# A change to a kernel

A Trainium2 kernel in raw Bass. Each change is traced through the code before it is run; then its result is given, and at the end why.

## The inputs

From the reference program:

~~~python
kernel_name = 'mk_adaln_attn_ffn_d1_seqx_r4_e42df1'
~~~

The reference program's inputs, by name, type and shape:

~~~text
x: float32 [32, 64, 1024]
itok_B_0_15: int32 [32]
itok_B_1_14: int32 [32]
L0_cond_weights: float32 [16, 64, 64]
L0_attn_Wq: float32 [1024, 1024]
L0_attn_Wk: float32 [1024, 1024]
L0_attn_Wv: float32 [1024, 1024]
L0_attn_Wo: float32 [1024, 1024]
L0_cond2_weight: float32 [16, 1024, 1024]
L0_ffn_gate_w: float32 [1025, 3]
L0_ffn_gate_b: float32 [3]
L0_ffn_w1: float32 [3, 1024, 1024]
L0_ffn_b1: float32 [3, 1024]
L0_ffn_w2: float32 [3, 1024, 1024]
L0_ffn_b2: float32 [3, 1024]
~~~

## The kernel

This version passes the check below. Parts that the changes do not touch are left out, as marked.

~~~python
from contextlib import ExitStack
import numpy as np
import concourse.bass as bass
from concourse import mybir
F32 = mybir.dt.float32
F32R = mybir.dt.float32r
I32 = mybir.dt.int32
ALU = mybir.AluOpType
ACT = mybir.ActivationFunctionType
AX = mybir.AxisListType
P = 128
B, T, D = 32, 64, 1024
HEADS, DH = 16, 64
NE = 3
BT = 512
BB = BT // T
NBLK = B * T // BT
NC = D // P
NP = BT // P
# ... lines 20 to 37 stand in the diff
USE_IT = tuple(u + NF // 2 + NC // 2 for u in USE_SLABS)
R_SHIFT, R_PICK, R_COEF, R_STEPS = 9, 21, 33, 44
SPAN0 = 4
C_ID, C_TWO, C_SEL, C_MASK, C_ROT, C_ONE, C_EIGHT, C_FROM, C_TO = 0, 128, 192, 320, 448, 512, 516, 520, 528
C_END = C_TO + BB
def shape_constants():
# ... lines 44 to 52 left out
    plus, minus = np.cos(angle) + np.sin(angle), np.cos(angle) - np.sin(angle)
    c[:, C_ROT:C_ROT + T] = np.concatenate([plus, minus, plus, minus])
    c[:, C_ONE] = 1.0
    c[:, C_EIGHT:C_EIGHT + 4] = tok[:, None] % 4 == np.arange(4)[None, :]
    c[:, C_FROM:C_FROM + BB] = BB - np.arange(BB)
# ... lines 58 to 64 stand in the diff
        snap = (lambda v: v) if fixed else eng.snap
        self.i, self.last = i, last
        self.pos = snap(i * POS_ALL + POS_IT)
        self.fills = [snap(i * FILLS + FILLS0[s]) for s in (0, 3)]
        self.use = [snap(i * USE_IT[j] + USE0[j]) for j in range(2)]
        self.batch = snap(i * BB)
        self.slab = snap(i * NC + NC)
        self.act = snap(i * (NE * NC))
        self.f0 = POS_FLAST if last else POS_F
        self.fuse = (0, 0) if last else USE_SLABS
    def filled(self, off):
        return self.fills[off % RING == 3] + (off // RING + 1)
def build(nc, x_pairs, x_cols, ids_mix, ids_adapter, mix_w, wq, wk, wv, wo, adapter_w, gate_w,
          gate_last, gate_b, w1, b1, w2, b2, consts, out):
    ctx = ExitStack()
    with ctx:
        def sb(name, shape, dt=F32):
            return ctx.enter_context(nc.sbuf_tensor(name, shape, dt))
        def sem(name):
            return ctx.enter_context(nc.semaphore(name))
# ... lines 85 to 90 stand in the diff
        ot_hi = sb("ot_hi", [P, NC, BT], F32R)
        ot_lo = sb("ot_lo", [P, NC, BT], F32R)
        yy = sb("yy", [P, NC, BB, 2, T], F32R)
        xT = sb("xT", [P, NC, BT])
        scratch = sb("scratch", [P, 4 * D])
        x_nat = scratch[:, :].rearrange("p (n d) -> p n d", n=NP)
# ... lines 97 to 104 left out
        mix = qk_land[:, 1].rearrange("p c h u i -> p (c h u i)")[:, 0:NP * P].rearrange("p (n k) -> p n k", n=NP)
# ... lines 106 to 126 left out
        idm = sb("idm", [1, B], I32)
        ida = sb("ida", [1, B], I32)
# ... lines 129 to 146 left out
        banks = ctx.enter_context(nc.psum_tensor("banks", [P, 8, 512], F32))
        GB = [0, 1]
# ... lines 149 to 155 stand in the diff
            return banks[:, pair[0]:pair[1] + 1, :].rearrange("p a (n h t) -> p (a n) h t", n=2, h=2)
# ... lines 157 to 166 stand in the diff
        w_lo = sem("w_lo")
        x_hi, x_lo = sem("x_hi"), sem("x_lo")
        mixw_hi, mixw_lo = sem("mixw_hi"), sem("mixw_lo")
        gwr_hi, gwr_lo = sem("gwr_hi"), sem("gwr_lo")
        mixed = sem("mixed")
        h_hi, h_lo = sem("h_hi"), sem("h_lo")
        gemm_done = sem("gemm_done")
        drained = [sem("drained0"), sem("drained1")]
# ... lines 175 to 180 left out
        pv_done, o_hi, o_lo = sem("pv_done"), sem("o_hi"), sem("o_lo")
        x1_hi, x1_lo = sem("x1_hi"), sem("x1_lo")
        y_copied, abs_summed = sem("y_copied"), sem("abs_summed")
        yt_done, y_hi, y_lo = sem("yt_done"), sem("y_hi"), sem("y_lo")
        lt_done, lt_copied = sem("lt_done"), sem("lt_copied")
        router_mm, router_exp, picked_mm = sem("router_mm"), sem("router_exp"), sem("picked_mm")
        r_step = sem("r_step")
        coef_ready, coef_spread = sem("coef_ready"), sem("coef_spread")
        spans_ready = sem("spans_ready")
        act_scaled, act_hi, act_lo = sem("act_scaled"), sem("act_hi"), sem("act_lo")
        bias_added = sem("bias_added")
        out_stored = [sem("out_stored0"), sem("out_stored1")]
# ... lines 193 to 198 stand in the diff
            first = eng.value_load(spans[0:1, 0, bass.ds(e, 1)], min_val=0, max_val=BB - SPAN0)
            size = eng.value_load(spans[0:1, 1, bass.ds(e, 1)], min_val=SPAN0, max_val=BB)
# ... lines 201 to 205 left out
        def _(sp):
            def fill(pos, s, src):
                sp.wait_ge(w_hi, pos + 1)
                sp.wait_ge(w_lo, pos + 1)
                sp.dma_start(raw[:, s, :], src).then_inc(raw_ready[s], 16)
# ... lines 211 to 230 stand in the diff
            sp.dma_start(gw_last[:, :], gate_last.to_broadcast((P, NE))).then_inc(const_landed, 16)
            sp.dma_start(gb[:, :], gate_b.to_broadcast((P, NE))).then_inc(const_landed, 16)
            sp.dma_start(b1_t[:, :, :], b1).then_inc(const_landed, 16)
            sp.dma_start(b2_t[:, :, :], b2).then_inc(const_landed, 16)
            with sp.Fori(0, NC) as m:
                for j in range(2):
                    sp.wait_ge(w_hi, m * SLAB0 + (j + 1))
                    if j == 1:
# ... lines 239 to 252 stand in the diff
                k = Counts(sp, i, last)
                if not last:
# ... lines 255 to 271 stand in the diff
                            for s in range(RING):
                                fill(k.pos + (g * RING + (k.f0 + (e * 2 + j) * NC + s)), s,
                                     w[g * RING + (e * NC + s), :, :])
                if not last:
                    with sp.If(i < NBLK - 2):
                        sp.wait_ge(act_lo, k.act + NE * NC)
# ... lines 278 to 291 stand in the diff
                even, odd = qk_land[:, j, :, :, 0, :], qk_land[:, j, :, :, 1, :]
                pool.wait_ge(qk_landed[j], slab * 16 + 16)
                pool.wait_ge(w_hi, pos + 1)
# ... lines 295 to 318 left out
            def iteration(i, last):
                k = Counts(pool, i, last)
# ... lines 321 to 327 stand in the diff
                    softmax(k.slab + (NC - 1))
                    zero_mix()
                for n in range(NC):
                    use = k.fuse[n % 2] + NF // 2 - NC // 2 + n // 2
                    done = k.use[n % 2] + (use + 2)
                    if not last:
                        done = pool.snap(done)
# ... lines 335 to 347 left out
        def _(pe):
# ... lines 349 to 352 left out
            def wait_piece(pos):
                pe.wait_ge(w_hi, pos + (1 + RING))
                pe.wait_ge(w_lo, pos + (1 + RING))
# ... lines 356 to 361 left out
            def chunks(s, bank, src, cs, ready=None, span=(0, BB)):
# ... lines 363 to 365 left out
                for c in cs:
                    if ready is not None:
                        ready_hi, ready_lo, base = ready
                        pe.wait_ge(ready_hi, base + (c + 1))
                        pe.wait_ge(ready_lo, base + (c + 1))
                    w = slice(c * P, c * P + P)
                    hi, lo = moving(src, c, span)
                    mm = three(dst, w_hi_t[:, s, w], w_lo_t[:, s, w], hi, lo, c == 0, c == NC - 1)
                return mm
            def gemm(pos, s, bank, use, src, ready=None, n=1, span=(0, BB)):
# ... lines 376 to 387 stand in the diff
                    for p in range(NP):
                        w = slice(p * P, p * P + P)
# ... lines 390 to 395 stand in the diff
                pe.wait_ge(v_lo, slab + 1)
                for h in range(2):
                    for p in range(NP):
                        mm = pe.transpose(banks[:, TB[h], p * P:p * P + P], probs[:, h, p, :], ident)
                    mm.then_inc(pt_done, 1)
            def outputs(slab, pair):
# ... lines 402 to 409 left out
            def turn_values(copied):
                pe.wait_ge(drained[0], copied)
                for p in range(NP):
                    w = slice(p * P, p * P + P)
                    mm = pe.transpose(banks[:, TB[0], w], vT[:, w], ident)
                mm.then_inc(vt_done, 1)
            def scores(slab):
                pe.wait_ge(qk_hi, slab * 2 + 2)
                pe.wait_ge(qk_lo, slab * 2 + 2)
                for p in range(NP):
                    for h in range(2):
                        w, r = slice(p * P, p * P + P), slice(h * DH, h * DH + DH)
# ... lines 422 to 443 stand in the diff
                    wait_turned(k, b - 1)
                for c in range(NC):
                    mm = pe.matmul(banks[:, TB[1], c * T:c * T + T], y_nat[:, c * P:c * P + P],
                                   cst[:, C_TWO:C_TWO + T], start=True, stop=True)
                mm.then_inc(yt_done, 1)
            def wait_turned(k, b):
# ... lines 450 to 460 stand in the diff
                    turn_probs(m - 1)
                gemm(pos + 2, 2, 0, m * 2 + 1, "ha", n=2)
                if not first:
# ... lines 464 to 469 stand in the diff
            pe.wait_ge(gwr_lo, 1)
            plain_slab(0, True)
            with pe.Fori(1, NC) as m:
                plain_slab(m, False)
            for n in range(2):
                wait_piece(POS_O0 + n)
                pe.wait_ge(drained[n], USE_SLABS[n] + 1)
                chunks(n, GB[n], "ot", range(NC - 1), (o_hi, o_lo, 0) if n == 0 else None)
            turn_probs(NC - 1)
# ... lines 479 to 513 stand in the diff
            def expert_piece(k, f, g, ready=None, span=(0, BB)):
                src = "ha" if f // NC % 2 else "yy"
                gemm(k.pos + (g * RING + (k.f0 + f)), f % RING, f % 2,
                     k.use[f % 2] + (g * 2 + (k.fuse[f % 2] + f // 2)), src, ready, 1, span)
# ... lines 518 to 523 stand in the diff
                for c in range(NC):
                    for u in range(2):
                        mm = pe.matmul(dst, gw_two[:, c, :], yy[:, c, :, u, :],
                                       start=(c == 0 and u == 0), stop=(c == NC - 1 and u == 1))
                mm.then_inc(lt_done, 1)
                expert_piece(k, 0, 0)
                pe.wait_ge(abs_summed, k.batch + BB)
# ... lines 531 to 575 left out
                    for_span(pe, k, e, pieces)
# ... lines 577 to 595 stand in the diff
        @block.scalar
        def _(act):
            def copy(dst, src):
                return act.activation(dst, src, ACT.Copy)
            def split(pos, s, filled, n=1):
                act.wait_ge(raw_ready[s], filled * 16)
                if not (isinstance(pos, int) and pos < RING):
# ... lines 603 to 616 stand in the diff
                act.wait_ge(drained[j], rotated)
                copy(qk_hi_t[:, j, :], rot[:, j, :]).then_inc(qk_hi, 1)
            def exp(slab):
                act.wait_ge(sm_shift, slab + 1)
                act.activation(probs, probs, ACT.Exp).then_inc(sm_exp, 1)
            def probs_hi(slab):
                for h in range(2):
                    act.wait_ge(pt_done, slab * 2 + (h + 1))
                    copy(pt_hi_t[:, h, :], banks[:, TB[h], :]).then_inc(pt_hi, 1)
            def copy_values(done):
                act.wait_ge(gemm_done, done)
                copy(vT, banks[:, GB[0], :]).then_inc(drained[0], 1)
            def values_hi(slab):
                act.wait_ge(vt_done, slab + 1)
                copy(v_hi_t[:, :, :].rearrange("p n k -> p (n k)"), banks[:, TB[0], :]).then_inc(v_hi, 1)
            def out_hi(slab, m, pair):
                act.wait_ge(pv_done, slab + 1)
                for h in range(2):
                    r = slice(h * DH, h * DH + DH)
                    ins = copy(ot_hi[r, m, :].rearrange("p (n t) -> p n t", n=NP), o_banks(pair)[r, :, h, :])
                ins.then_inc(o_hi, 1)
# ... lines 638 to 646 stand in the diff
                yt = banks[:, TB[1], :].rearrange("p (c t) -> p c t", c=NC)
                copy(yy[:, :, b, 0, :], yt).then_inc(y_hi, 1)
                for u, t in enumerate((slice(VISION, T), slice(0, VISION))):
                    ins = act.activation(junk[:, :, t], yt[:, :, t], ACT.Abs, accum_out=abs_sum_t[:, u, b:b + 1])
                ins.then_inc(abs_summed, 1)
            act.sem_inc(w_hi, RING)
            def plain_slab(m, first):
# ... lines 654 to 662 left out
                if not first:
                    out_hi(m - 1, m - 1, YB)
# ... lines 665 to 673 stand in the diff
            plain_slab(0, True)
# ... lines 675 to 693 stand in the diff
                    split(k.pos + (g * RING + off), off % RING, k.filled(off) + g)
                def activate(e, f, g, func):
                    act.wait_ge(gemm_done, k.pos + (g * RING + (k.f0 + f + 1)))
                    act.activation(act_t[:, f % 2, :], banks[:, GB[f % 2], :], func,
                                   bias=b1_t[:, e, bass.ds(g * RING + f % NC, 1)])\
                        .then_inc(drained[f % 2], 1)
                def scaled_hi(e, m, g):
# ... lines 701 to 707 stand in the diff
                act.wait_ge(lt_done, k.i + 1)
                copy(l_two[:, :], banks[0:8, YB[0], :]).then_inc(lt_copied, 1)
# ... lines 710 to 742 left out
            def iteration(i, last):
                k = Counts(act, i, last)
# ... lines 745 to 768 stand in the diff
                            rotated_hi(slab, 0, k.use[0] + (2 * m + 2))
                        elif piece == "k":
                            ahead(off)
                            rotated_hi(slab, 1, k.use[1] + (m + 2))
# ... lines 773 to 801 stand in the diff
        @block.vector
        def _(dve):
            def minus(dst, src, hi):
                return dve.tensor_tensor(dst, src, hi.bitcast(F32), ALU.subtract)
            def lo_piece(pos, s, n=1):
                dve.wait_ge(w_hi, pos + (1 + RING))
                minus(w_lo_t[:, s, :], raw[:, s, :], w_hi_t[:, s, :]).then_inc(w_lo, n)
# ... lines 809 to 812 left out
            def split_x(blk):
                for p in range(NP):
                    w = slice(p * P, p * P + P)
                    dve.wait_ge(x_hi, blk * NP + (p + 1))
                    minus(ha_lo[:, :, w], x_nat[:, p, :].rearrange("p (c d) -> p c d", c=NC),
# ... lines 818 to 825 stand in the diff
                dve.wait_ge(gemm_done, done)
                dve.tensor_tensor(rot[:, j, :].rearrange("p (b t) -> p b t", b=BB),
                                  banks[:, GB[j], :].rearrange("p (b t) -> p b t", b=BB), rot_f, ALU.mult)\
                    .then_inc(drained[j], 1)
            def rotated_lo(slab, j, rotated):
                dve.wait_ge(qk_hi, slab * 2 + (j + 1))
                dve.wait_ge(drained[j], rotated)
                minus(qk_lo_t[:, j, :], rot[:, j, :], qk_hi_t[:, j, :]).then_inc(qk_lo, 1)
# ... lines 834 to 842 left out
            def softmax_sum(slab):
                dve.wait_ge(sm_exp, slab + 1)
                dve.tensor_reduce(row_sum[:, :], pr, AX.X, ALU.add).then_inc(sm_sum, 1)
                dve.wait_ge(sm_sum, slab + 1)
                dve.reciprocal(row_inv[:, :], row_sum[:, :]).then_inc(sm_inv, 1)
            def probs_lo(slab):
                for h in range(2):
                    dve.wait_ge(pt_hi, slab * 2 + (h + 1))
                    minus(pt_lo_t[:, h, :], banks[:, TB[h], :], pt_hi_t[:, h, :]).then_inc(pt_lo, 1)
            def values_lo(slab):
                dve.wait_ge(v_hi, slab + 1)
                minus(v_lo_t[:, :, :].rearrange("p n k -> p (n k)"), banks[:, TB[0], :],
                      v_hi_t[:, :, :].rearrange("p n k -> p (n k)")).then_inc(v_lo, 1)
            def out_lo(slab, m, pair):
                dve.wait_ge(o_hi, slab + 1)
                for h in range(2):
                    r = slice(h * DH, h * DH + DH)
                    ins = minus(ot_lo[r, m, :].rearrange("p (n t) -> p n t", n=NP), o_banks(pair)[r, :, h, :],
                                ot_hi[r, m, :].rearrange("p (n t) -> p n t", n=NP))
                ins.then_inc(o_lo, 1)
            def turned_y(k, b):
                dve.wait_ge(y_hi, k.batch + (b + 1))
                dve.wait_ge(abs_summed, k.batch + (b + 1))
                minus(yy[:, :, b, 1, :], banks[:, TB[1], :].rearrange("p (c t) -> p c t", c=NC),
                      yy[:, :, b, 0, :]).then_inc(y_lo, 1)
# ... lines 868 to 953 left out
            def plain_slab(m, first):
# ... lines 955 to 966 left out
                lo_piece(m * SLAB0 + (SLAB0 + 1), 1)
# ... lines 968 to 976 stand in the diff
            plain_slab(0, True)
            with dve.Fori(1, NC) as m:
                plain_slab(m, False)
            softmax_sum(NC - 1)
# ... lines 981 to 1001 stand in the diff
                    lo_piece(k.pos + (g * RING + off), off % RING)
                def scale(e, f, g=0):
                    if e * NC + f % NC > 1:
                        dve.wait_ge(act_lo, k.act + (g * RING + (e * NC + f % NC - 1)))
                    dve.wait_ge(drained[f % 2], k.use[f % 2] + (g * 2 + (k.fuse[f % 2] + f // 2 + 2)))
# ... lines 1007 to 1071 left out
            def iteration(i, last):
                k = Counts(dve, i, last)
# ... lines 1074 to 1091 stand in the diff
                                softmax_sum(slab - 1)
                            rotate(0, k.pos + (off + 1))
                            rotated_lo(slab, 0, k.use[0] + (2 * m + 2))
                        elif piece == "k":
                            rotate(1, k.pos + (off + 1))
# ... lines 1097 to 1119 stand in the diff
def kernel(**inputs):
    import concourse.bacc as _bacc
# ... lines 1122 to 1156 left out
~~~

## The check

Each version is built for the chip and then run in the instruction-level simulator with its race detector on. The run must end, and the outputs must be finite and agree with the reference within bounds. A version can fail by a data race, a semaphore race, a deadlock, NaN or inf, wrong values, a read of memory that it has not written, or a refusal by the build. The simulator fills memory that was never written with NaN and refuses most reads of bytes that still belong to an earlier tile.

## Change 1, to the kernel above

~~~diff
--- before.py
+++ after.py
@@ -20,18 +20,25 @@
 RING = 4
 GC = 8
 VISION = int(T * 0.3)
+WARM = 13
 WOVEN = ["q", 0, 1, "k", 2, 3, "v", 4, 5, 6, 7]
 NW = len(WOVEN)
-LAST = ["q", 0, 1, "k", 2, 3, 4, 5, 6, 7, "v"]
+NWOVEN = 6
+PLAIN = ["q", "k", "v"]
+FIRST = BB - NWOVEN
+WO = [("o", 0), ("o", 1)]
+for _c in range(NC):
+    WO += [(b, _c) for b in range(FIRST)] + ([("o", _c + 2)] if _c + 2 < NC else [])
+NWO = len(WO)
 SLAB0 = RING
 POS_O0 = NC * SLAB0
-POS_IT = POS_O0 + NC
+POS_IT = POS_O0 + NWO
 NF = NE * 2 * NC
-POS_F = NC * NW
-POS_FLAST = BB * NC
+POS_F = NWOVEN * NW + (NC - NWOVEN) * len(PLAIN)
+POS_FLAST = NWOVEN * NC
 POS_O = POS_F + NF
-POS_ALL = POS_O + NC
-FILLS0 = (NC + NC // RING,) * 3 + (NC // RING,)
+POS_ALL = POS_O + NWO
+FILLS0 = (NC + NWO // RING,) * 3 + (NWO // RING,)
 FILLS = POS_ALL // RING
 USE_SLABS = (2 * NC, NC)
 USE0 = tuple(u + NC // 2 for u in USE_SLABS)
@@ -58,7 +65,9 @@
     c[:, C_TO:C_TO + BB] = 1 + np.arange(BB)
     return c
 def order(m):
-    return WOVEN if m < NC - 1 else LAST
+    return WOVEN if m < NWOVEN else PLAIN
+def slab_pos(m):
+    return min(m, NWOVEN) * NW + max(m - NWOVEN, 0) * len(PLAIN)
 class Counts:
     def __init__(self, eng, i, last):
         fixed = isinstance(i, int)
@@ -85,6 +94,7 @@
         raw = sb("raw", [P, RING, D])
         w_hi_t = sb("w_hi_t", [P, RING, D], F32R)
         w_lo_t = sb("w_lo_t", [P, RING, D], F32R)
+        warm = raw[:, RING - 1, 0:BT]
         qk_land = sb("qk_land", [P, 2, NC, 2, 2, 32])
         ha_hi = sb("ha_hi", [P, NC, BT], F32R)
         ha_lo = sb("ha_lo", [P, NC, BT], F32R)
@@ -149,7 +159,7 @@
         YB = [2, 3]
         TB = [4, 5]
         SB = [6, 7]
-        MB = TB + SB
+        MB = GB + [TB[0], YB[1]]
         CB = [SB[0], SB[1], YB[0]]
         ident = cst[:, C_ID:C_ID + P]
         def o_banks(pair):
@@ -157,10 +167,11 @@
         const_landed = sem("const_landed")
         ids_landed = sem("ids_landed")
         mix_zeroed = sem("mix_zeroed")
+        warm_zeroed = sem("warm_zeroed")
         gw_zeroed = sem("gw_zeroed")
         raw_ready = [sem(f"raw_ready{s}") for s in range(RING)]
         qk_landed = [sem("q_landed"), sem("k_landed")]
-        x_landed = sem("x_landed")
+        x_landed = [sem("x_landed0"), sem("x_landed1")]
         mix_landed = sem("mix_landed")
         xT_landed = [sem("xT_landed0"), sem("xT_landed1")]
         w_hi = sem("w_hi")
@@ -193,6 +204,15 @@
         block = ctx.enter_context(nc.Block())
         N_CONST = 7
         HC = NC // 2
+        def load_mix(eng, blk, zeroed):
+            eng.wait_ge(mix_zeroed, zeroed)
+            for b in range(BB):
+                a = eng.value_load(idm[0:1, bass.ds(blk * BB + b, 1)], min_val=0, max_val=15)
+                h = b % 2
+                eng.dma_start(mix[h * T:h * T + T, b // 2, h * T:h * T + T], mix_w[a, :, :])\
+                   .then_inc(mix_landed, 16)
+        def out_banks(m):
+            return YB if m >= NWOVEN else SB
         def adapter_banks(k, b):
             return ((YB, SB)[b % 2], 2) if k.last else (YB, 1)
         def for_span(eng, k, e, body):
@@ -211,20 +231,17 @@
             def land(m, js=(0, 1)):
                 for j, w in [(j, (wq, wk)[j]) for j in js]:
                     sp.dma_start(qk_land[:, j], w[m, :, :]).then_inc(qk_landed[j], 16)
-            def load_mix(blk, zeroed):
-                sp.wait_ge(mix_zeroed, zeroed)
-                for b in range(BB):
-                    a = sp.value_load(idm[0:1, bass.ds(blk * BB + b, 1)], min_val=0, max_val=15)
-                    h = b % 2
-                    sp.dma_start(mix[h * T:h * T + T, b // 2, h * T:h * T + T], mix_w[a, :, :])\
-                      .then_inc(mix_landed, 16)
+            def load_tokens(blk):
+                for h in range(2):
+                    p = slice(h * NP // 2, (h + 1) * NP // 2)
+                    sp.dma_start(x_nat[:, p, :], x_pairs[blk, :, p, :]).then_inc(x_landed[h], 16)
             def load_x(blk, zeroed):
-                sp.dma_start(x_nat, x_pairs[blk, :, :, :]).then_inc(x_landed, 16)
-                load_mix(blk, zeroed)
+                load_tokens(blk)
+                load_mix(sp, blk, zeroed)
             sp.dma_start(idm[:, :], ids_mix).then_inc(ids_landed, 16)
-            sp.dma_start(x_nat, x_pairs[0, :, :, :]).then_inc(x_landed, 16)
+            load_tokens(0)
             sp.wait_ge(ids_landed, 16)
-            load_mix(0, 1)
+            load_mix(sp, 0, 1)
             sp.dma_start(ida[:, :], ids_adapter).then_inc(const_landed, 16)
             sp.dma_start(cst[:, :], consts).then_inc(const_landed, 16)
             sp.dma_start(gw[:, :, :], gate_w).then_inc(const_landed, 16)
@@ -239,14 +256,18 @@
                         sp.wait_ge(mixw_lo, 1)
                     land(m, (j,))
                 fill(m * SLAB0 + 2, 2, wv[m, :, :])
-            for n in range(6):
-                fill(POS_O0 + n, n % RING, wo[n, :, :])
+            def fill_wo(pos0, js, blk):
+                ids = [sp.value_load(ida[0:1, bass.ds(blk * BB + b, 1)], min_val=0, max_val=15)
+                       for b in range(FIRST)]
+                for j in js:
+                    b, c = WO[j]
+                    fill(pos0 + j, j % RING, wo[c, :, :] if b == "o" else adapter_w[ids[b] * NC + c, :, :])
+            sp.wait_ge(const_landed, 16 * N_CONST)
+            fill_wo(POS_O0, range(6), 0)
             sp.wait_ge(pt_done, 2 * NC)
             sp.wait_ge(vt_done, NC)
             load_x(1, 2)
-            for n in range(6, NC):
-                fill(POS_O0 + n, n % RING, wo[n, :, :])
-            sp.wait_ge(const_landed, 16 * N_CONST)
+            fill_wo(POS_O0, range(6, NWO), 0)
             def iteration(i, last):
                 if not last:
                     mixw = sp.snap(i + 2)
@@ -255,17 +276,26 @@
                     land(0, (0,))
                     sp.wait_ge(mixw_lo, mixw)
                     land(0, (1,))
-                for b in range(BB):
-                    a = sp.value_load(ida[0:1, bass.ds(i * BB + b, 1)], min_val=0, max_val=15)
-                    for w, piece in enumerate(range(NC) if last else order(b)):
-                        off = b * (NC if last else NW) + w
-                        if piece == "v":
-                            fill(k.pos + off, off % RING, wv[b, :, :])
-                            if b < NC - 1:
-                                sp.wait_ge(w_hi, k.pos + (b * NW + WOVEN.index("k") + 1 + RING))
-                                land(b + 1)
-                        elif isinstance(piece, int):
-                            fill(k.pos + off, off % RING, adapter_w[a * NC + piece, :, :])
+                def adapters(b):
+                    return sp.value_load(ida[0:1, bass.ds(i * BB + b, 1)], min_val=0, max_val=15) * NC
+                if last:
+                    for b in range(FIRST, BB):
+                        a = adapters(b)
+                        for c in range(NC):
+                            off = (b - FIRST) * NC + c
+                            fill(k.pos + off, off % RING, adapter_w[a + c, :, :])
+                else:
+                    for m in range(NC):
+                        a = adapters(m + FIRST) if m < NWOVEN else None
+                        for w, piece in enumerate(order(m)):
+                            off = slab_pos(m) + w
+                            if piece == "v":
+                                fill(k.pos + off, off % RING, wv[m, :, :])
+                                if m < NC - 1:
+                                    sp.wait_ge(w_hi, k.pos + (slab_pos(m) + order(m).index("k") + 1 + RING))
+                                    land(m + 1)
+                            elif isinstance(piece, int):
+                                fill(k.pos + off, off % RING, adapter_w[a + piece, :, :])
                 for e in range(NE):
                     for j, w in enumerate((w1, w2)):
                         with sp.Fori(0, NC // RING) as g:
@@ -278,14 +308,14 @@
                         blk = nc.s_assert_within(i + 2, 2, NBLK - 1, skip_runtime_bounds_check_because=
                                                  "the branch is taken only where i + 2 is a block")
                         load_x(blk, i + 3)
-                    for n in range(NC):
-                        fill(k.pos + (POS_O + n), n % RING, wo[n, :, :])
+                    fill_wo(k.pos + POS_O, range(NWO), i + 1)
             with sp.Fori(0, NBLK - 1) as i:
                 iteration(i, False)
             iteration(NBLK - 1, True)
         @block.gpsimd
         def _(pool):
             pool.memset(mix, 0.0).then_inc(mix_zeroed, 1)
+            pool.memset(warm, 0.0).then_inc(warm_zeroed, 1)
             pool.memset(gw_two[:, :, :].bitcast(F32), 0.0).then_inc(gw_zeroed, 1)
             def take(j, slab, pos, s):
                 r = raw[:, s, :].rearrange("p (c h u i) -> p c h u i", c=NC, h=2, u=2)
@@ -321,7 +351,7 @@
                 if not last:
                     for m in range(NC):
                         for j, what in enumerate("qk"):
-                            off = m * NW + order(m).index(what)
+                            off = slab_pos(m) + order(m).index(what)
                             take(j, k.slab + m, k.pos + off, off % RING)
                         if m > 0:
                             softmax(k.slab + (m - 1))
@@ -376,12 +406,12 @@
                 wait_piece(pos)
                 pe.wait_ge(drained[bank], use + 1)
                 chunks(s, GB[bank], src, range(NC), ready, span).then_inc(gemm_done, n)
-            def mix_tokens(blk):
+            def mix_tokens(blk, cs=range(NC)):
                 pe.wait_ge(mixw_hi, blk + 1)
                 pe.wait_ge(mixw_lo, blk + 1)
                 pe.wait_ge(x_hi, blk * NP + NP)
                 pe.wait_ge(x_lo, blk * NP + NP)
-                for c in range(NC):
+                for c in cs:
                     if c >= len(MB):
                         pe.wait_ge(h_hi, blk * NC + (c - 3))
                         pe.wait_ge(h_lo, blk * NC + (c - 3))
@@ -390,6 +420,9 @@
                         mm = three(banks[:, MB[c % 4], w], ha_hi[:, c, w], ha_lo[:, c, w],
                                    mix_hi[:, p, :], mix_lo[:, p, :], True, True)
                     mm.then_inc(mixed, 1)
+            def mix_left(base):
+                pe.wait_ge(h_hi, base + 6)
+                pe.wait_ge(h_lo, base + 6)
             def turn_probs(slab):
                 pe.wait_ge(sm_probs, slab + 1)
                 pe.wait_ge(v_hi, slab + 1)
@@ -422,22 +455,23 @@
                         mm = three(banks[:, SB[h], w], qk_hi_t[r, 0, w], qk_lo_t[r, 0, w],
                                    qk_hi_t[r, 1, w], qk_lo_t[r, 1, w], True, True)
                 mm.then_inc(score_done, 1)
-            def adapter_piece(k, b, c, off):
-                wait_piece(k.pos + off)
+            def adapter_piece(pos, s, batch, b, c, pair):
+                wait_piece(pos)
                 if b == 0:
-                    pe.wait_ge(x1_hi, k.batch + (c + 1))
-                    pe.wait_ge(x1_lo, k.batch + (c + 1))
-                pair, lag = adapter_banks(k, b)
-                if c == 0 and b >= lag:
-                    pe.wait_ge(y_copied, k.batch + (b - lag + 1))
+                    pe.wait_ge(x1_hi, batch + (c + 1))
+                    pe.wait_ge(x1_lo, batch + (c + 1))
                 still = yy[:, c, b, :, :].rearrange("p u t -> p (u t)")
                 for half in range(2):
                     w = slice(half * 512, half * 512 + 512)
-                    pe.matmul(banks[:, pair[half], :], still, w_hi_t[:, off % RING, w],
-                              start=(c == 0), stop=False)
-                    mm = pe.matmul(banks[:, pair[half], :], still, w_lo_t[:, off % RING, w],
+                    pe.matmul(banks[:, pair[half], :], still, w_hi_t[:, s, w], start=(c == 0), stop=False)
+                    mm = pe.matmul(banks[:, pair[half], :], still, w_lo_t[:, s, w],
                                    start=False, stop=(c == NC - 1))
                 mm.then_inc(gemm_done, 1)
+            def next_adapter(k, b, c, off):
+                pair, lag = adapter_banks(k, b)
+                if c == 0:
+                    pe.wait_ge(y_copied, k.batch + (b - lag + 1))
+                adapter_piece(k.pos + off, off % RING, k.batch, b, c, pair)
             def turn_y(k, b):
                 pe.wait_ge(y_copied, k.batch + (b + 1))
                 if b > 0:
@@ -450,11 +484,18 @@
                 pe.wait_ge(y_hi, k.batch + (b + 1))
                 pe.wait_ge(y_lo, k.batch + (b + 1))
                 pe.wait_ge(abs_summed, k.batch + (b + 1))
-            def project(pos0, use, n, ready=None):
-                gemm(pos0 + n, n % RING, n % 2, use[n % 2] + n // 2, "ot", ready)
+            def project(pos0, use, batch, js):
+                for j in js:
+                    b, c = WO[j]
+                    if b == "o":
+                        gemm(pos0 + j, j % RING, c % 2, use[c % 2] + c // 2, "ot")
+                    else:
+                        adapter_piece(pos0 + j, j % RING, batch, b, c, (YB, SB)[b])
             ones = cst[:, C_ONE:C_ONE + 1].to_broadcast((P, P))
             def plain_slab(m, first):
                 pos = m * SLAB0
+                if first:
+                    mix_left(0)
                 gemm(pos, 0, 0, m * 2, "ha", (h_hi, h_lo, 0) if first else None)
                 gemm(pos + 1, 1, 1, m, "ha")
                 if not first:
@@ -464,6 +505,9 @@
                     outputs(m - 1, YB)
                 turn_values(m * 2 + 3)
                 scores(m)
+            pe.wait_ge(warm_zeroed, 1)
+            for _ in range(WARM):
+                pe.matmul(banks[:, GB[0], :], warm[:, 0:P], warm, start=True, stop=True)
             mix_tokens(0)
             pe.wait_ge(const_landed, 16 * N_CONST)
             pe.wait_ge(gwr_hi, 1)
@@ -479,35 +523,38 @@
             outputs(NC - 1, YB)
             for n in range(2):
                 chunks(n, GB[n], "ot", [NC - 1], (o_hi, o_lo, 0)).then_inc(gemm_done, 1)
-            for n in range(2, NC):
-                project(POS_O0, USE_SLABS, n)
+            project(POS_O0, USE_SLABS, 0, range(2, NWO))
             def woven_slab(k, m):
                 slab = k.slab + m
                 for w, piece in enumerate(order(m)):
-                    off = m * NW + w
+                    off = slab_pos(m) + w
                     if piece == "q":
+                        if m == 0:
+                            mix_left(k.batch + NC)
                         gemm(k.pos + off, off % RING, 0, k.use[0] + 2 * m, "ha",
                              (h_hi, h_lo, k.batch + NC) if m == 0 else None)
                     elif piece == "k":
                         gemm(k.pos + off, off % RING, 1, k.use[1] + m, "ha")
                         if m > 0:
-                            if m > 1:
-                                wait_turned(k, m - 2)
+                            wait_turned(k, min(m, BB - 1))
                             turn_probs(slab - 1)
                     elif piece == "v":
                         gemm(k.pos + off, off % RING, 0, k.use[0] + (2 * m + 1), "ha")
+                        if m == NWOVEN:
+                            pe.wait_ge(y_copied, k.batch + BB)
                         if m > 0:
-                            outputs(slab - 1, SB)
-                        if m == NC - 1:
-                            turn_y(k, m)
+                            outputs(slab - 1, out_banks(m))
+                        if m == NWOVEN:
+                            turn_y(k, BB - 1)
+                        if m >= NWOVEN:
                             turn_values(k.use[0] + (2 * m + 3))
                     else:
-                        adapter_piece(k, m, piece, off)
-                        if piece == 4 and m < NC - 1:
+                        next_adapter(k, m + FIRST, piece, off)
+                        if piece == 4:
                             turn_values(k.use[0] + (2 * m + 3))
                         if piece == 5 and m > 0:
-                            turn_y(k, m - 1)
-                if m > 0:
+                            turn_y(k, m + FIRST - 1)
+                if 0 < m < NWOVEN:
                     pe.wait_ge(o_hi, slab)
                     pe.wait_ge(o_lo, slab)
                 scores(slab)
@@ -518,6 +565,9 @@
             def experts(k):
                 if k.last:
                     turn_y(k, BB - 1)
+                else:
+                    pe.wait_ge(o_hi, k.slab + (NC - 1))
+                    pe.wait_ge(o_lo, k.slab + (NC - 1))
                 pe.wait_ge(y_hi, k.batch + BB)
                 pe.wait_ge(y_lo, k.batch + BB)
                 dst = banks[0:GC, YB[0], :].rearrange("p (b t) -> p b t", b=BB)
@@ -577,19 +627,26 @@
             def iteration(i, last):
                 k = Counts(pe, i, last)
                 if last:
-                    for b in range(BB):
+                    turn_y(k, 0)
+                    for b in range(FIRST, BB):
                         for c in range(NC):
-                            adapter_piece(k, b, c, b * NC + c)
-                            if c == 3 and b > 0:
+                            next_adapter(k, b, c, (b - FIRST) * NC + c)
+                            if c == 3:
                                 turn_y(k, b - 1)
                     experts(k)
                     return
-                mix_tokens(i + 1)
+                mix_tokens(i + 1, range(3))
+                pe.wait_ge(y_copied, k.batch + 1)
+                mix_tokens(i + 1, (3,))
+                turn_y(k, 0)
+                mix_tokens(i + 1, (4, 5))
+                turn_y(k, 1)
+                mix_tokens(i + 1, (6, 7))
                 for m in range(NC):
                     woven_slab(k, m)
                 experts(k)
-                for n in range(NC):
-                    project(k.pos + POS_O, [k.use[j] + (USE_SLABS[j] + NF // 2) for j in range(2)], n)
+                project(k.pos + POS_O, [k.use[j] + (USE_SLABS[j] + NF // 2) for j in range(2)], k.slab,
+                        range(NWO))
             with pe.Fori(0, NBLK - 1) as i:
                 iteration(i, False)
             iteration(NBLK - 1, True)
@@ -603,14 +660,14 @@
                     act.wait_ge(gemm_done, pos - (RING - 1))
                 copy(w_hi_t[:, s, :], raw[:, s, :]).then_inc(w_hi, n)
             def split_x(blk):
-                act.wait_ge(x_landed, blk * 16 + 16)
                 for p in range(NP):
+                    act.wait_ge(x_landed[p // (NP // 2)], blk * 16 + 16)
                     copy(ha_hi[:, :, p * P:p * P + P], x_nat[:, p, :].rearrange("p (c d) -> p c d", c=NC))\
                         .then_inc(x_hi, 1)
                 act.wait_ge(mix_landed, blk * (16 * BB) + 16 * BB)
                 copy(mix_hi[:, :, :], mix).then_inc(mixw_hi, 1)
-            def mixed_hi(blk):
-                for c in range(NC):
+            def mixed_hi(blk, cs=range(NC)):
+                for c in cs:
                     act.wait_ge(mixed, blk * NC + (c + 1))
                     copy(ha_hi[:, c, :], banks[:, MB[c % 4], :]).then_inc(h_hi, 1)
             def rotated_hi(slab, j, rotated):
@@ -638,9 +695,8 @@
             def x1_piece(batch, n, added):
                 act.wait_ge(drained[n % 2], added)
                 copy(yy[:, n, :, 0, :], xT[:, n, :].rearrange("p (b t) -> p b t", b=BB)).then_inc(x1_hi, 1)
-            def copy_y(k, b, done):
+            def copy_y(b, done, pair):
                 act.wait_ge(gemm_done, done)
-                pair, _ = adapter_banks(k, b)
                 copy(y_nat, banks[:, pair[0]:pair[0] + 2, :].rearrange("p a n -> p (a n)")).then_inc(y_copied, 1)
             def turned_y(k, b):
                 act.wait_ge(yt_done, k.batch + (b + 1))
@@ -665,9 +721,11 @@
                 split(m * SLAB0 + (SLAB0 + 1), 1, m + 2)
                 values_hi(m)
             split_x(0)
+            mixed_hi(0, range(NC - 2))
             split(0, 0, 1)
+            mixed_hi(0, [NC - 2])
             split(1, 1, 1)
-            mixed_hi(0)
+            mixed_hi(0, [NC - 1])
             act.wait_ge(const_landed, 16 * N_CONST)
             act.wait_ge(gw_zeroed, 1)
             copy(gw_two[:, :, 0:NE], gw[:, :, :]).then_inc(gwr_hi, 1)
@@ -675,19 +733,20 @@
             with act.Fori(1, NC) as m:
                 plain_slab(m, False)
             exp(NC - 1)
-            split(POS_O0 + 2, 2, FILLS0[2] - 1)
+            k0 = Counts(act, 0, False)
+            split(POS_O0 + 2, 2, k0.filled(2 - NWO))
             probs_hi(NC - 1)
             out_hi(NC - 1, NC - 1, YB)
-            k0 = Counts(act, 0, False)
-            def project_piece(pos, filled, n, batch, use):
-                split(pos, (n + 3) % RING, filled)
-                x1_piece(batch, n, use[n % 2] + (n // 2 + 2))
-            for n in range(NC):
-                off = n + 3 - NC
-                filled = k0.filled(off) if off >= 0 else FILLS0[(n + 3) % RING] - (1 if off < -RING else 0)
-                project_piece(POS_IT + off, filled, n, 0, USE_SLABS)
-                if n == 3:
-                    split_x(1)
+            def project(k, off0, batch, use, split_next):
+                for j, (b, n) in enumerate(WO):
+                    if j == NWO - 1:
+                        copy_y(0, k.pos + (off0 + j), YB)
+                    split(k.pos + (off0 + j + 3), (j + 3) % RING, k.filled(off0 + j + 3))
+                    if b == "o":
+                        x1_piece(batch, n, use[n % 2] + (n // 2 + 2))
+                        if n == 3:
+                            split_next()
+            project(k0, -NWO, 0, USE_SLABS, lambda: split_x(1))
             def experts(k):
                 def split_ahead(f, g=0):
                     off = k.f0 + f + 3
@@ -701,7 +760,7 @@
                     act.wait_ge(act_scaled, k.act + (g * RING + (e * NC + m + 1)))
                     copy(ha_hi[:, g * RING + m, :], scaled_t[:, m % 2, :]).then_inc(act_hi, 1)
                 if k.last:
-                    copy_y(k, BB - 1, k.pos + k.f0)
+                    copy_y(BB - 1, k.pos + k.f0, SB)
                     turned_y(k, BB - 1)
                 else:
                     exp(k.slab + (NC - 1))
@@ -745,24 +804,48 @@
                 def ahead(off):
                     split(k.pos + (off + 3), (off + 3) % RING, k.filled(off + 3))
                 if last:
-                    for b in range(BB):
+                    turned_y(k, 0)
+                    copy_y(1, k.pos, SB)
+                    for b in range(FIRST, BB):
                         for c in range(NC):
-                            ahead(b * NC + c) if c or not b else None
-                            if c == 0 and b > 0:
-                                copy_y(k, b - 1, k.pos + b * NC)
-                                ahead(b * NC + c)
-                            if c == 4 and b > 0:
+                            off = (b - FIRST) * NC + c
+                            if c == 0 and b > FIRST:
+                                copy_y(b - 1, k.pos + off, adapter_banks(k, b - 1)[0])
+                            ahead(off)
+                            if c == 4:
                                 turned_y(k, b - 1)
                     experts(k)
                     return
-                mixed_hi(i + 1)
+                mixed_hi(i + 1, range(4))
+                turned_y(k, 0)
+                copy_y(1, k.pos, SB)
+                mixed_hi(i + 1, (4, 5))
+                turned_y(k, 1)
+                mixed_hi(i + 1, (6, 7))
                 for m in range(NC):
                     slab = k.slab + m
+                    if m >= NWOVEN:
+                        off = slab_pos(m)
+                        if m == NWOVEN:
+                            copy_y(BB - 1, k.pos + off, YB)
+                        exp(slab - 1)
+                        rotated_hi(slab, 0, k.use[0] + (2 * m + 2))
+                        rotated_hi(slab, 1, k.use[1] + (m + 2))
+                        probs_hi(slab - 1)
+                        ahead(off)
+                        copy_values(k.pos + (off + 3))
+                        out_hi(slab - 1, m - 1, out_banks(m))
+                        if m == NWOVEN:
+                            turned_y(k, BB - 1)
+                        ahead(off + 1)
+                        values_hi(slab)
+                        ahead(off + 2)
+                        continue
                     for w, piece in enumerate(order(m)):
-                        off = m * NW + w
+                        off = slab_pos(m) + w
                         if piece == "q":
                             if m > 0:
-                                copy_y(k, m - 1, k.pos + off)
+                                copy_y(m + FIRST - 1, k.pos + off, YB)
                             ahead(off)
                             if m > 0:
                                 exp(slab - 1)
@@ -773,29 +856,21 @@
                             if m > 0:
                                 probs_hi(slab - 1)
                         elif piece == "v":
-                            if m == NC - 1:
-                                copy_y(k, m, k.pos + off)
                             ahead(off)
                             copy_values(k.pos + (off + 1))
                             if m > 0:
-                                out_hi(slab - 1, m - 1, SB)
-                            if m == NC - 1:
-                                turned_y(k, m)
-                                values_hi(slab)
+                                out_hi(slab - 1, m - 1, out_banks(m))
                         else:
                             ahead(off)
-                            if piece == 4 and m < NC - 1:
+                            if piece == 4:
                                 values_hi(slab)
                             if piece == 6 and m > 0:
-                                turned_y(k, m - 1)
+                                turned_y(k, m + FIRST - 1)
                 experts(k)
-                for n in range(NC):
-                    off = POS_O + n + 3
-                    project_piece(k.pos + off, k.filled(off), n, k.slab,
-                                  [k.use[j] + (USE_SLABS[j] + NF // 2) for j in range(2)])
-                    if n == 3:
-                        with act.If(i < NBLK - 2):
-                            split_x(i + 2)
+                def split_next():
+                    with act.If(i < NBLK - 2):
+                        split_x(i + 2)
+                project(k, POS_O, k.slab, [k.use[j] + (USE_SLABS[j] + NF // 2) for j in range(2)], split_next)
             with act.Fori(0, NBLK - 1) as i:
                 iteration(i, False)
             iteration(NBLK - 1, True)
@@ -818,8 +893,8 @@
                           ha_hi[:, :, w]).then_inc(x_lo, 1)
                 dve.wait_ge(mixw_hi, blk + 1)
                 minus(mix_lo[:, :, :], mix, mix_hi[:, :, :]).then_inc(mixw_lo, 1)
-            def mixed_lo(blk):
-                for c in range(NC):
+            def mixed_lo(blk, cs=range(NC)):
+                for c in cs:
                     dve.wait_ge(h_hi, blk * NC + (c + 1))
                     minus(ha_lo[:, c, :], banks[:, MB[c % 4], :], ha_hi[:, c, :]).then_inc(h_lo, 1)
             def rotate(j, done):
@@ -968,9 +1043,11 @@
                 values_lo(m)
                 softmax_max(m)
             split_x(0)
+            mixed_lo(0, range(NC - 2))
             lo_piece(0, 0)
+            mixed_lo(0, [NC - 2])
             lo_piece(1, 1)
-            mixed_lo(0)
+            mixed_lo(0, [NC - 1])
             dve.wait_ge(const_landed, 16 * N_CONST)
             dve.wait_ge(gwr_hi, 1)
             minus(gw_two[:, :, 4:4 + NE], gw[:, :, :], gw_two[:, :, 0:NE]).then_inc(gwr_lo, 1)
@@ -981,21 +1058,24 @@
             lo_piece(POS_O0 + 2, 2)
             probs_lo(NC - 1)
             out_lo(NC - 1, NC - 1, YB)
-            def project_piece(pos, blk, n, ahead, batch, use):
-                if n % HC == 0:
-                    dve.wait_ge(xT_landed[n // HC], blk * 16 + 16)
-                dve.wait_ge(gemm_done, pos + 1)
-                dve.tensor_tensor(xT[:, n, :], banks[:, GB[n % 2], :], xT[:, n, :], ALU.add)\
-                    .then_inc(drained[n % 2], 1)
-                lo_piece(ahead, (n + 3) % RING)
-                dve.wait_ge(x1_hi, batch + (n + 1))
-                dve.wait_ge(drained[n % 2], use[n % 2] + (n // 2 + 2))
-                minus(yy[:, n, :, 1, :], xT[:, n, :].rearrange("p (b t) -> p b t", b=BB),
-                      yy[:, n, :, 0, :]).then_inc(x1_lo, 1)
-            for n in range(NC):
-                project_piece(POS_O0 + n, 0, n, POS_O0 + n + 3, 0, USE_SLABS)
-                if n == 3:
-                    split_x(1)
+            def project(pos0, blk, batch, use, split_next):
+                for j, (b, n) in enumerate(WO):
+                    if b != "o":
+                        lo_piece(pos0 + j + 3, (j + 3) % RING)
+                        continue
+                    if n % HC == 0:
+                        dve.wait_ge(xT_landed[n // HC], blk * 16 + 16)
+                    dve.wait_ge(gemm_done, pos0 + j + 1)
+                    dve.tensor_tensor(xT[:, n, :], banks[:, GB[n % 2], :], xT[:, n, :], ALU.add)\
+                        .then_inc(drained[n % 2], 1)
+                    lo_piece(pos0 + j + 3, (j + 3) % RING)
+                    dve.wait_ge(x1_hi, batch + (n + 1))
+                    dve.wait_ge(drained[n % 2], use[n % 2] + (n // 2 + 2))
+                    minus(yy[:, n, :, 1, :], xT[:, n, :].rearrange("p (b t) -> p b t", b=BB),
+                          yy[:, n, :, 0, :]).then_inc(x1_lo, 1)
+                    if n == 3:
+                        split_next()
+            project(POS_O0, 0, 0, USE_SLABS, lambda: split_x(1))
             def experts(k):
                 def ahead(f, g=0):
                     off = k.f0 + f + 3
@@ -1074,18 +1154,40 @@
                 def ahead(off):
                     lo_piece(k.pos + (off + 3), (off + 3) % RING)
                 if last:
-                    for b in range(BB):
+                    turned_y(k, 0)
+                    for b in range(FIRST, BB):
                         for c in range(NC):
-                            ahead(b * NC + c)
-                            if c == 4 and b > 0:
+                            ahead((b - FIRST) * NC + c)
+                            if c == 4:
                                 turned_y(k, b - 1)
                     experts(k)
                     return
-                mixed_lo(i + 1)
+                mixed_lo(i + 1, range(4))
+                turned_y(k, 0)
+                mixed_lo(i + 1, (4, 5))
+                turned_y(k, 1)
+                mixed_lo(i + 1, (6, 7))
                 for m in range(NC):
                     slab = k.slab + m
+                    if m >= NWOVEN:
+                        off = slab_pos(m)
+                        softmax_sum(slab - 1)
+                        rotate(0, k.pos + (off + 1))
+                        rotated_lo(slab, 0, k.use[0] + (2 * m + 2))
+                        rotate(1, k.pos + (off + 2))
+                        rotated_lo(slab, 1, k.use[1] + (m + 2))
+                        probs_lo(slab - 1)
+                        ahead(off)
+                        out_lo(slab - 1, m - 1, out_banks(m))
+                        if m == NWOVEN:
+                            turned_y(k, BB - 1)
+                        ahead(off + 1)
+                        values_lo(slab)
+                        ahead(off + 2)
+                        softmax_max(slab)
+                        continue
                     for w, piece in enumerate(order(m)):
-                        off = m * NW + w
+                        off = slab_pos(m) + w
                         ahead(off)
                         if piece == "q":
                             if m > 0:
@@ -1097,23 +1199,20 @@
                             rotated_lo(slab, 1, k.use[1] + (m + 2))
                             if m > 0:
                                 probs_lo(slab - 1)
-                        elif piece == "v" and m > 0:
-                            out_lo(slab - 1, m - 1, SB)
-                            if m == NC - 1:
-                                turned_y(k, m)
-                                values_lo(slab)
-                        elif piece == 4 and m < NC - 1:
+                        elif piece == "v":
+                            if m > 0:
+                                out_lo(slab - 1, m - 1, out_banks(m))
+                        elif piece == 4:
                             values_lo(slab)
                         elif piece == 6 and m > 0:
-                            turned_y(k, m - 1)
+                            turned_y(k, m + FIRST - 1)
                     softmax_max(slab)
                 experts(k)
-                for n in range(NC):
-                    project_piece(k.pos + (POS_O + n), i + 1, n, k.pos + (POS_O + n + 3), k.slab,
-                                  [k.use[j] + (USE_SLABS[j] + NF // 2) for j in range(2)])
-                    if n == 3:
-                        with dve.If(i < NBLK - 2):
-                            split_x(i + 2)
+                def split_next():
+                    with dve.If(i < NBLK - 2):
+                        split_x(i + 2)
+                project(k.pos + POS_O, i + 1, k.slab, [k.use[j] + (USE_SLABS[j] + NF // 2) for j in range(2)],
+                        split_next)
             with dve.Fori(0, NBLK - 1) as i:
                 iteration(i, False)
             iteration(NBLK - 1, True)
~~~

### Trace

1. Hunks in order.
 - Constants: WARM=13, NWOVEN=6, FIRST=2, list WO (NWO=24), and new definitions of POS_IT, POS_F, POS_FLAST, POS_ALL and FILLS0.
 - `order`/`slab_pos`: six woven slabs, two plain.
 - `warm` names raw slot 3, columns 0:512. MB becomes [0,1,4,3].
 - `warm_zeroed` is new and `x_landed` is split in two. `load_mix` moves, and `out_banks` is added.
 - SP: `load_tokens`, `fill_wo`, a reordered const wait, new adapter loops.
 - Pool: memset of `warm`, take offsets.
 - PE: `mix_tokens(cs)`, `mix_left`, adapter b=0 and b=1 inside `project`, turn_y order, warm matmuls, o_hi/o_lo wait in experts, last iteration.
 - ACT and DVE: matching order of mixed, copy_y, turned_y, split and project.

2. Constants. WO is o0, o1, then (0,c),(1,c),o(c+2) for c=0..5, then (0,6),(1,6),(0,7),(1,7): 2+16+6=24. POS_O0=32, POS_IT=56, POS_F=66+6=72, POS_O=120, POS_ALL=144, POS_FLAST=48; all are multiples of 4, so `off % RING` is a true slot. FILLS=36. FILLS0 is 8+6=14 for slots 0..2 and 6 for slot 3. `k0.filled(2-24)`: -22//4=-6, 14-6+1=9, eight plain fills plus one. `filled(-21)` is 6-6+1=1, slot 3's first fill. At POS_O+26=146, 36+1 more fills is the next iteration's slot 2 piece. The counts agree.

3. Warm-up. `pool.memset(warm, 0.0).then_inc(warm_zeroed, 1)` and `pe.wait_ge(warm_zeroed, 1)` order write and read. Both operands are F32, the moving one is 512 wide, and the output is one bank. Could a fill overwrite slot 3 during the read? Plain slabs use slots 0..2. The first slot 3 fill is pos 35, behind `sp.wait_ge(w_hi, pos + 1)`; late splits wait on gemm_done, which follows the warm matmuls. Mixing then restarts bank 0 with start=True. TensorE matmuls complete in program order by the Trainium skill's TensorE page.

4. Token and constant loads. Each half of x_nat increments its own semaphore by 16 per block. ACT waits `x_landed[p // (NP // 2)]` at blk*16+16, p=0,1 on half 0 and 2,3 on half 1. Ida is among seven const loads, and `const_landed, 16 * N_CONST` now precedes `fill_wo`. blk reaches at most i+1=3, so the id index is at most 25 for FIRST=2.

5. Mix banks. c=0..7 use 0,1,4,3,0,1,4,3. For c=4, `blk * NC + (c - 3)` means c=0 was evacuated by both readers; c=7 needs four. Is bank 0 or 1 still read by the output projection? Piece (0,7), j=22, waits x1_hi and x1_lo for n=7; that x1_lo follows the DVE drain of every o piece. Bank 3 holds adapter 0 until `pe.wait_ge(y_copied, k.batch + 1)`, placed before c=3. Slab 0's q writes bank 0 after `mix_left`, count base+6: c=4 and c=5 are evacuated. Banks 4 and 3 (c=6,7) are protected by q's chunk waits up to base+8 before turn_values or an adapter touches them.

6. Adapter pieces in project. Could (0,0), j=2, meet old contents of YB or SB? It waits x1_hi/x1_lo batch+1, produced by ACT and DVE after experts in their own FIFO order; initially they follow out_hi/out_lo and the softmax reads. (1,c) follows (0,c), so both have x1 c. Groups b=0 and b=1 own banks 2,3 and 6,7, so the start of one clears no bit of the other, as the Trainium skill's PSUM page defines the zero region.

7. Progress of project. ACT at j splits j+3, which needs gemm j-1. At j=3 it needs (0,0), whose x1(0) was made at j=0. o7 is j=19 and x1(7) precedes (0,7), j=22. At j=23 `copy_y(0, k.pos + (off0 + j), YB)` waits gemm_done 32+23=55 in the first project: pieces through j=22, the end of adapter 0. The split of j+3=26 comes after it, but PE needs only pieces through 22, split at j=19. DVE makes the same 24 low splits. No cycle.

8. Start of an iteration. ACT: mixed 0..3, turned_y(0), copy_y(1), mixed 4,5, turned_y(1), mixed 6,7. PE: c=0..2, y_copied wait, c=3, turn_y(0), c=4,5, turn_y(1), c=6,7. DVE matches. copy_y(1) waits gemm_done k.pos (j=23 done) and overwrites y_nat after yt_done for 0. turn_y(1) waits for it and for bank 5 through wait_turned(0). SB is copied before scores(0): slab 0's first adapter, b=2, waits y_copied batch+2.

9. Woven slabs. m=1: copy_y(2) at q, adapter 3 waits batch+3, `wait_turned(k, 1)` before turn_probs, turn_y(2) at piece 5. m=5: adapter 7, turn_y(6). Each bank 5 use waits for the previous turned_y. m=1..5 put outputs in SB, and scores wait o_hi/o_lo at slab.

10. Plain slab 6, offset 66. Pieces 66..68 were split by ahead(63..65). ACT copies y7, exponentiates slab 5, runs `rotated_hi` for q and k, then splits 69. Pool takes q6,k6, does softmax(5), then takes q7. Can ACT's split of 69 starve it? exp(5) precedes that split, and DVE's softmax_sum has no need of it. SP lands slab 7 after v6's fill and k6's split, both early. take k7 (70) needs only piece 66 freed. PE waits y_copied batch+8 before outputs on YB, then turn_y(7), then turn_values; ACT does out_hi, turned_y, values_hi in that order.

11. Slab 7, offset 69. Are its outputs free to overwrite slab 6's in YB? turn_probs waits v_hi and v_lo of slab 6, and values_hi/values_lo were issued after out_hi/out_lo on their engines. `wait_turned(k, 7)` matches turn_y(7) in slab 6. The router writes YB[0]; the added `o_hi, k.slab + (NC - 1)` and o_lo waits equal the count after those outputs.

12. Last iteration. b=2..7, offsets 0..47, banks alternate YB/SB. b=2 waits y_copied batch+1, b=3 batch+2, b=4 batch+3 (copy_y(2) at offset 8). turn_y(1) at b=2,c=3 meets turned_y(1) at c=4. b=7 is in SB and is copied with gemm_done k.pos+48.

13. Storage overlap. The definitions of y_nat and junk are left out. If y_nat lies in scratch, copy_y(0) at j=23 could meet x_nat. split_x runs at n=3, j=7, and DVE's later w_lo gates PE's j=22, so x_nat has been read. Overlap of either with mix_hi or mix_lo cannot be judged from the printed lines.

14. Weighing. No printed count, bank or wait fails. The riskiest new access is the mix writing bank 3 behind adapter 0, closed by `pe.wait_ge(y_copied, k.batch + 1)`, with `mix_left` next for banks 0 and 1. The remaining doubt is unseen aliasing and the rest of experts. The forecast is a pass.

Verdict before the run: it passes the check (chance of passing: 80 in 100).

### Result

The version passed the check.

## Why change 1 passed

A near version failed with a data race:

~~~text
PsumBankConflict: PSUM bank conflict (core 0): PE WRITE(banks) and the earlier Activation READ(banks) both use PSUM bank 0, partitions 0-31, and nothing orders them: the earlier instruction is Activation instruction #160 and engine PE is only synchronized with Activation instructions through #159.
Prior Instruction I-19632 : ACT Activation wait:S[mixed]>=R[Activation_tmp_19629] out=[dt.float32r@ha_hi_set+2048:[[4096, 128], [1, 512]]] in=[dt.float32@banks_set:[[4096, 128], [1, 512]], 0, 1, 0] func=ActivationFunctionType.Copy  update:S[h_hi]++1
[cut]
~~~

From that version to this one (the hunks that bear on the fault; 4 others are left out):

~~~diff
--- before.py
+++ after.py
@@ -421,4 +421,7 @@
                                    mix_hi[:, p, :], mix_lo[:, p, :], True, True)
                     mm.then_inc(mixed, 1)
+            def mix_left(base):
+                pe.wait_ge(h_hi, base + 6)
+                pe.wait_ge(h_lo, base + 6)
             def turn_probs(slab):
                 pe.wait_ge(sm_probs, slab + 1)
@@ -492,4 +495,6 @@
             def plain_slab(m, first):
                 pos = m * SLAB0
+                if first:
+                    mix_left(0)
                 gemm(pos, 0, 0, m * 2, "ha", (h_hi, h_lo, 0) if first else None)
                 gemm(pos + 1, 1, 1, m, "ha")
@@ -525,4 +530,6 @@
                     off = slab_pos(m) + w
                     if piece == "q":
+                        if m == 0:
+                            mix_left(k.batch + NC)
                         gemm(k.pos + off, off % RING, 0, k.use[0] + 2 * m, "ha",
                              (h_hi, h_lo, k.batch + NC) if m == 0 else None)
~~~

The easiest place to break is bank 0 under the moved mix. `MB = GB + [TB[0], YB[1]]` gives banks 0, 1, 4, 3, so c=4 is mixed into bank 0 and c=5 into bank 1, the banks the q and k gemms write next. The last mixing steps need only `h_hi` base+4 (c=7). The q gemm's first chunk waits for base+1, already met. Its start could therefore overwrite bank 0 while Activation still copies c=4 out of it.

`mix_left` waits `h_hi` and `h_lo` at base+6, so both engines have emptied c=0 to c=5. Base+5 would cover bank 0. Banks 4 and 3 (c=6, 7) are covered by the q chunks' waits up to base+8.

The near version lacked `mix_left`. Its message names a PE write against an Activation read of bank 0 with output `ha_hi_set+2048`, and 4·512=2048 is c=4. PE was synchronized only through #159, one short of #160. The message is cut before the PE instruction; the q gemm is the likely writer. Four other hunks between the two versions are not shown, and `mix_left` was not run apart from them.

The deciding rule comes from the message: two engines on one bank and quadrant need an ordering. The PSUM page agrees and calls it a hardware collision. In the old kernel `MB = TB + SB` kept the mix off banks 0 and 1.

The trace in hindsight. The forecast was right. Step 5 decided it: it found that slab 0's q writes bank 0 and closed that with `mix_left`, "count base+6: c=4 and c=5 are evacuated". The near run shows exactly that c=4 read unprotected. Step 14 ranked bank 3 first and `mix_left` next; the run shows bank 0 to be the one hit.

Recounted: NWO=24, POS_IT=56, POS_ALL=144, first `copy_y(0)` at gemm_done 55.

Step 13 rested on left-out definitions of `y_nat` and `junk`, and step 14 left the rest of experts open. The pass settles both for the simulator only.

To carry over. When a scratch set of PSUM banks is moved onto banks the next gemm writes, count the readers' semaphore for the last use of each bank, and check that the next writer waits for that count rather than for its first operand only.
